# Attention-edge loop of the GATv2 layers: score sums accumulated in PSUM and copied to SBUF once per chunk, with the per-head weighting work redivided between ScalarE and VectorE

A Trainium2 kernel in raw Bass, reviewed for correctness before it was run.

## The reference

~~~python
import numpy as np
import jax
import jax.numpy as jnp
def _softmax(x, axis=-1):
    return jax.nn.softmax(x, axis=axis)
def _gelu(x):
    return jax.nn.gelu(x, approximate=True)
def _silu(x):
    return jax.nn.silu(x)
def _sigmoid(x):
    return jax.nn.sigmoid(x)
def _layernorm(x, axis=-1, eps=1e-05):
    m = jnp.mean(x, axis=axis, keepdims=True)
    v = jnp.var(x, axis=axis, keepdims=True)
    return (x - m) / jnp.sqrt(v + eps)
def _scatter_add(tgt, idx, src, axis=0):
    return tgt.at[idx].add(src)
def _segment_sum(src, seg, n):
    return jax.ops.segment_sum(src, seg, n)
kernel_name = 'mk_gnn_preln_d2_gnn_r16_51bd5f'
def setup_inputs(seed: int=0):
    np.random.seed(seed)
    _w = jnp.asarray
    def _rec_inputs():
        import jax
        import jax.numpy as jnp
        _gk = jax.random.key(seed)
        x = -0.0005121 + 1.001 * jax.random.normal(jax.random.fold_in(_gk, 1), (6250, 128), jnp.float32)
        src = jax.random.randint(jax.random.fold_in(_gk, 2), (100000,), 0, 6250, jnp.int32)
        dst = jnp.minimum((6250 * jax.random.uniform(jax.random.fold_in(_gk, 3), (100000,)) ** 2.0).astype(jnp.int32), 99999)
        _o = jnp.argsort(dst, stable=True)
        src = src[_o]
        dst = dst[_o]
        return (x, src, dst)
    x, src, dst = _rec_inputs()
    def _L0_gnn_setup():
        import jax, jax.numpy as jnp
        import numpy as np
        N = 25000
        E = 25000
        D = 128
        H = 3
        NEG_SLOPE = 0.2
        BN_EPS = 1e-05
        def _gatv2(x, edge_index, Wl, bl, Wr, br, att, bias):
            n = x.shape[0]
            h, d = att.shape
            loops = jnp.arange(n)
            src = jnp.concatenate([edge_index[0], loops])
            dst = jnp.concatenate([edge_index[1], loops])
            xl = (x @ Wl + bl).reshape(n, h, d)
            xr = (x @ Wr + br).reshape(n, h, d)
            e = jax.nn.leaky_relu(xl[src] + xr[dst], NEG_SLOPE)
            score = jnp.einsum('ehd,hd->eh', e, att)
            m = jax.ops.segment_max(score, dst, num_segments=n)
            ex = jnp.exp(score - m[dst])
            denom = jax.ops.segment_sum(ex, dst, num_segments=n)
            alpha = ex / denom[dst]
            out = jax.ops.segment_sum(alpha[:, :, None] * xl[src], dst, num_segments=n)
            return out.reshape(n, h * d) + bias
        def _batchnorm(x, gamma, beta):
            mu = jnp.mean(x, axis=0)
            var = jnp.var(x, axis=0)
            return gamma * (x - mu) * jax.lax.rsqrt(var + BN_EPS) + beta
        key = jax.random.key(seed)
        ks = iter(jax.random.split(key, 32))
        s = 0.1
        p = {}
        p['x'] = jax.random.normal(next(ks), (N, D), jnp.float32)
        p['edge_index'] = jax.random.randint(next(ks), (2, E), 0, N, jnp.int64)
        for i in (1, 2):
            p[f'Wl{i}'] = s * jax.random.normal(next(ks), (D, H * D), jnp.float32)
            p[f'bl{i}'] = jnp.zeros((H * D,), jnp.float32)
            p[f'Wr{i}'] = s * jax.random.normal(next(ks), (D, H * D), jnp.float32)
            p[f'br{i}'] = jnp.zeros((H * D,), jnp.float32)
            p[f'att{i}'] = s * jax.random.normal(next(ks), (H, D), jnp.float32)
            p[f'bc{i}'] = jnp.zeros((H * D,), jnp.float32)
            p[f'g{i}'] = jnp.ones((D,), jnp.float32)
            p[f'be{i}'] = jnp.zeros((D,), jnp.float32)
        p['W1'] = s * jax.random.normal(next(ks), (H * D, D), jnp.float32)
        p['b1'] = jnp.zeros((D,), jnp.float32)
        p['W2'] = s * jax.random.normal(next(ks), (2 * H * D, D), jnp.float32)
        p['b2'] = jnp.zeros((D,), jnp.float32)
        return p
    _L0_gnn_all = _L0_gnn_setup()
    _L0_gnn_in = {k: v for k, v in _L0_gnn_all.items() if k in ('Wl1', 'bl1', 'Wr1', 'br1', 'att1', 'bc1', 'g1', 'be1', 'Wl2', 'bl2', 'Wr2', 'br2', 'att2', 'bc2', 'g2', 'be2', 'W1', 'b1', 'W2', 'b2')}
    del _L0_gnn_all
    def _L1_gnn_setup():
        import jax, jax.numpy as jnp
        import numpy as np
        N_NODES = 3125
        N_EDGES = 50000
        D_MODEL = 128
        N_HEAD = 8
        key = jax.random.key(seed)
        k1, k2, k3, k4, k5 = jax.random.split(key, 5)
        scale = 1.0 / np.sqrt(D_MODEL)
        return {'embeds': jax.random.normal(k1, (N_NODES, D_MODEL), dtype=jnp.float32), 'edge_index': jax.random.randint(k2, (2, N_EDGES), 0, N_NODES, dtype=jnp.int64), 'qTrans': jax.random.normal(k3, (D_MODEL, D_MODEL), dtype=jnp.float32) * scale, 'kTrans': jax.random.normal(k4, (D_MODEL, D_MODEL), dtype=jnp.float32) * scale, 'vTrans': jax.random.normal(k5, (D_MODEL, D_MODEL), dtype=jnp.float32) * scale, 'ln_scale': jnp.ones((D_MODEL,), dtype=jnp.float32), 'ln_bias': jnp.zeros((D_MODEL,), dtype=jnp.float32)}
    _L1_gnn_all = _L1_gnn_setup()
    _L1_gnn_in = {k: v for k, v in _L1_gnn_all.items() if k in ('qTrans', 'kTrans', 'vTrans', 'ln_scale', 'ln_bias')}
    del _L1_gnn_all
    return {'x': x, 'src': src, 'dst': dst, 'L0_gnn_Wl1': _L0_gnn_in['Wl1'], 'L0_gnn_bl1': _L0_gnn_in['bl1'], 'L0_gnn_Wr1': _L0_gnn_in['Wr1'], 'L0_gnn_br1': _L0_gnn_in['br1'], 'L0_gnn_att1': _L0_gnn_in['att1'], 'L0_gnn_bc1': _L0_gnn_in['bc1'], 'L0_gnn_g1': _L0_gnn_in['g1'], 'L0_gnn_be1': _L0_gnn_in['be1'], 'L0_gnn_Wl2': _L0_gnn_in['Wl2'], 'L0_gnn_bl2': _L0_gnn_in['bl2'], 'L0_gnn_Wr2': _L0_gnn_in['Wr2'], 'L0_gnn_br2': _L0_gnn_in['br2'], 'L0_gnn_att2': _L0_gnn_in['att2'], 'L0_gnn_bc2': _L0_gnn_in['bc2'], 'L0_gnn_g2': _L0_gnn_in['g2'], 'L0_gnn_be2': _L0_gnn_in['be2'], 'L0_gnn_W1': _L0_gnn_in['W1'], 'L0_gnn_b1': _L0_gnn_in['b1'], 'L0_gnn_W2': _L0_gnn_in['W2'], 'L0_gnn_b2': _L0_gnn_in['b2'], 'L1_gnn_qTrans': _L1_gnn_in['qTrans'], 'L1_gnn_kTrans': _L1_gnn_in['kTrans'], 'L1_gnn_vTrans': _L1_gnn_in['vTrans'], 'L1_gnn_ln_scale': _L1_gnn_in['ln_scale'], 'L1_gnn_ln_bias': _L1_gnn_in['ln_bias']}
def reference(x, src, dst, L0_gnn_Wl1, L0_gnn_bl1, L0_gnn_Wr1, L0_gnn_br1, L0_gnn_att1, L0_gnn_bc1, L0_gnn_g1, L0_gnn_be1, L0_gnn_Wl2, L0_gnn_bl2, L0_gnn_Wr2, L0_gnn_br2, L0_gnn_att2, L0_gnn_bc2, L0_gnn_g2, L0_gnn_be2, L0_gnn_W1, L0_gnn_b1, L0_gnn_W2, L0_gnn_b2, L1_gnn_qTrans, L1_gnn_kTrans, L1_gnn_vTrans, L1_gnn_ln_scale, L1_gnn_ln_bias):
    import jax
    import jax.numpy as jnp
    def _L0_gnn_ref(x, edge_index, Wl1, bl1, Wr1, br1, att1, bc1, g1, be1, Wl2, bl2, Wr2, br2, att2, bc2, g2, be2, W1, b1, W2, b2):
        import jax, jax.numpy as jnp
        import numpy as np
        N = 25000
        E = 25000
        D = 128
        H = 3
        NEG_SLOPE = 0.2
        BN_EPS = 1e-05
        def _gatv2(x, edge_index, Wl, bl, Wr, br, att, bias):
            n = x.shape[0]
            h, d = att.shape
            loops = jnp.arange(n)
            src = jnp.concatenate([edge_index[0], loops])
            dst = jnp.concatenate([edge_index[1], loops])
            xl = (x @ Wl + bl).reshape(n, h, d)
            xr = (x @ Wr + br).reshape(n, h, d)
            e = jax.nn.leaky_relu(xl[src] + xr[dst], NEG_SLOPE)
            score = jnp.einsum('ehd,hd->eh', e, att)
            m = jax.ops.segment_max(score, dst, num_segments=n)
            ex = jnp.exp(score - m[dst])
            denom = jax.ops.segment_sum(ex, dst, num_segments=n)
            alpha = ex / denom[dst]
            out = jax.ops.segment_sum(alpha[:, :, None] * xl[src], dst, num_segments=n)
            return out.reshape(n, h * d) + bias
        def _batchnorm(x, gamma, beta):
            mu = jnp.mean(x, axis=0)
            var = jnp.var(x, axis=0)
            return gamma * (x - mu) * jax.lax.rsqrt(var + BN_EPS) + beta
        x_in = _gatv2(x, edge_index, Wl1, bl1, Wr1, br1, att1, bc1)
        h = _batchnorm(x_in @ W1 + b1, g1, be1)
        h = jax.nn.relu(h)
        h2 = _gatv2(h, edge_index, Wl2, bl2, Wr2, br2, att2, bc2)
        out = jnp.concatenate([h2, x_in], axis=1) @ W2 + b2
        out = _batchnorm(out, g2, be2)
        return jax.nn.relu(out)
    def _L1_gnn_ref(embeds, edge_index, qTrans, kTrans, vTrans, ln_scale, ln_bias):
        import jax, jax.numpy as jnp
        import numpy as np
        N_NODES = 3125
        N_EDGES = 50000
        D_MODEL = 128
        N_HEAD = 8
        rows = edge_index[0]
        cols = edge_index[1]
        n, d = embeds.shape
        e = rows.shape[0]
        h = N_HEAD
        hd = d // h
        rowEmbeds = embeds[rows]
        colEmbeds = embeds[cols]
        q = (rowEmbeds @ qTrans).reshape(e, h, hd)
        k = (colEmbeds @ kTrans).reshape(e, h, hd)
        v = (colEmbeds @ vTrans).reshape(e, h, hd)
        att = jnp.einsum('ehd,ehd->eh', q, k)
        att = jnp.clip(att, -10.0, 10.0)
        expAtt = jnp.exp(att)
        attNorm = jax.ops.segment_sum(expAtt, rows, num_segments=n)[rows]
        att = expAtt / (attNorm + 1e-08)
        resEdges = (att[:, :, None] * v).reshape(e, d)
        res = jax.ops.segment_sum(resEdges, rows, num_segments=n)
        res = res + embeds
        mu = jnp.mean(res, axis=-1, keepdims=True)
        var = jnp.var(res, axis=-1, keepdims=True)
        out = (res - mu) * jax.lax.rsqrt(var + 1e-06) * ln_scale + ln_bias
        return out
    edge_index = jnp.stack([src, dst])
    h = jnp.maximum(_layernorm(x, axis=-1), 0.0)
    x = x + _L0_gnn_ref(h, edge_index, L0_gnn_Wl1, L0_gnn_bl1, L0_gnn_Wr1, L0_gnn_br1, L0_gnn_att1, L0_gnn_bc1, L0_gnn_g1, L0_gnn_be1, L0_gnn_Wl2, L0_gnn_bl2, L0_gnn_Wr2, L0_gnn_br2, L0_gnn_att2, L0_gnn_bc2, L0_gnn_g2, L0_gnn_be2, L0_gnn_W1, L0_gnn_b1, L0_gnn_W2, L0_gnn_b2)
    h = jnp.maximum(_layernorm(x, axis=-1), 0.0)
    x = x + _L1_gnn_ref(h, edge_index, L1_gnn_qTrans, L1_gnn_kTrans, L1_gnn_vTrans, L1_gnn_ln_scale, L1_gnn_ln_bias)
    return x
_drawn_inputs = setup_inputs
def setup_inputs(seed=0):
    import zlib
    import numpy as np
    out = dict(_drawn_inputs(seed))
    spreads = {'L0_gnn_bl1': (0.0, 0.39),
     'L0_gnn_br1': (0.0, 0.342),
     'L0_gnn_bc1': (0.0, 0.8),
     'L0_gnn_g1': (1.0, 0.2),
     'L0_gnn_be1': (0.0, 0.1),
     'L0_gnn_bl2': (0.0, 0.581),
     'L0_gnn_br2': (0.0, 0.531),
     'L0_gnn_bc2': (0.0, 0.8),
     'L0_gnn_g2': (1.0, 0.2),
     'L0_gnn_be2': (0.0, 0.1),
     'L0_gnn_b1': (0.0, 0.8),
     'L0_gnn_b2': (0.0, 0.8),
     'L1_gnn_ln_scale': (1.0, 0.2),
     'L1_gnn_ln_bias': (0.0, 0.1)}
    factors = {}
    for name, (base, spread) in spreads.items():
        noise = np.random.default_rng([zlib.crc32(name.encode()), seed]).standard_normal(out[name].shape)
        drawn = base * np.exp(spread * noise) if base else spread * noise
        out[name] = jnp.asarray(drawn.astype(out[name].dtype))
    for name, factor in factors.items():
        out[name] = (out[name] * factor).astype(out[name].dtype)
    return out
~~~

## The kernel before

This version passed the check below.

Parts that the change does not touch are left out, as marked.

~~~python
from contextlib import ExitStack
import concourse.bass as bass
from concourse import mybir
F32 = mybir.dt.float32
BF16 = mybir.dt.bfloat16
F16 = mybir.dt.float16
I32 = mybir.dt.int32
ALU = mybir.AluOpType
ACT = mybir.ActivationFunctionType
AX_X = mybir.AxisListType.X
PE, DVE = mybir.EngineType.PE, mybir.EngineType.DVE
ds = bass.ds
P = 128
N, D = 6250, 128
E = 100000
H = 3
HD = H * D
DW = D + 2
HE = H * DW
NB = -(-N // P)
NPAD = NB * P
TAIL = N - (NB - 1) * P
EC = 125
COLS = E // EC
CU = 8
RROWS = COLS // CU
DEEP = 16
MOVE = 8
PAD_KEY = 16384
SLOTROW = 1024
TG = SLOTROW // P
TILES = P * TG
SLOTS = TILES * P
G = 4
GS = 2
GROUPS = -(-((E + N + NB * (GS * P - 1)) // (GS * P)) // 16) * 16
T_DST = GROUPS * GS
CT = 16
CG = CT // GS
CROW = CT + 1
CR = H * CROW
SPARE = NB * HE
MIDDLE = T_DST * P // 2
T_SRC = -(-((E + NB * (P - 1)) // P) // (2 * G)) * 2 * G
assert max(T_DST, T_SRC) <= TILES and GROUPS <= 512
BLOCK_BITS = 6
assert NB <= 1 << BLOCK_BITS and G * BLOCK_BITS <= 24 and TILES % G == 0
LH = 8
KV = 2 * D
VW = D + LH
BIG = 3.0e38
SLOPE = 0.2
NODE_W = max((NB + 1) * HE, 2 * NPAD + NB * VW)
WORK_W = 14200
# ... lines 55 to 99 left out
class Core:
    def __init__(self, nc, ctx):
        self.nc, self.ctx = nc, ctx
        def sb(name, shape, dt):
            return ctx.enter_context(nc.sbuf_tensor(name, shape, dt))
# ... lines 105 to 128 left out
        self.psum = ctx.enter_context(nc.psum_tensor("bank", [P, 8 * 512], F32))
        self.bank = [self.psum[:, i * 512:(i + 1) * 512] for i in range(8)]
        def dram(name, shape, dt):
            return nc.dram_tensor(name, shape, dt, kind="Internal").ap()
# ... lines 133 to 143 left out
    def sem(self, name):
        s = self.nc.alloc_semaphore(name)
        self.passing.append(s)
        return s
    def gather_sem(self, name):
        return self.ctx.enter_context(self.nc.semaphore(name))
    def recycle(self):
# ... lines 151 to 155 left out
        for s in self.passing:
            self.nc.release_semaphore(s)
# ... lines 158 to 195 left out
def sort_by_dst(k, io, beside):
    nc = k.nc
    cut = Carver(k.node)
    HALF = CU // 2
# ... lines 200 to 207 left out
    CLASSES = 2 * HALF
# ... lines 209 to 216 left out
    W = HALF * NB
# ... lines 218 to 235 left out
    with nc.Block() as block:
# ... lines 237 to 244 left out
        def _(dve):
# ... lines 246 to 253 left out
            for n, name in enumerate(("dst", "src")):
                for half in range(2):
                    dve.wait_ge(turned, 2 * n + half + 1)
                    dst = key[name].rearrange("p (r g) -> p g r", g=CU)[:, 4 * half:4 * half + 4, :]
                    do(nc.vector.tensor_copy(dst, k.bank[2 * n + half][0:EC, 0:4 * RROWS].rearrange("p (g r) -> p g r", g=4)))
# ... lines 259 to 267 left out
        def _(pe):
            for n, name in enumerate(("dst", "src")):
                pe.wait_ge(rows_ready, n + 1)
                for half in range(2):
                    for g in range(4):
                        c = (4 * half + g) * EC
                        last = nc.tensor.transpose(k.bank[2 * n + half][0:EC, g * RROWS:(g + 1) * RROWS],
                                                   rows[name][:, c:c + EC], k.ident[0:RROWS, 0:RROWS])
                    last.then_inc(turned, 1)
    oh_ready = [k.sem(f"h_ready{s}") for s in range(2)]
    oh_free, blank = [k.sem(f"h_free{s}") for s in range(2)], k.sem("h_blank")
    counts = k.bank[0][:, 0:2 * W]
    halves = COLS // HALF
    HU = 8
# ... lines 282 to 313 left out
    with nc.Block() as block:
        @block.vector
        def _(dve):
# ... lines 317 to 324 left out
            do(nc.vector.memset(middle_row, float(MIDDLE)))
            dve.wait_ge(summed, 1)
            block_tiles(k, do, k.bank[1][:, 0:NB], tot_i, tiles_f, tend, tbase, blk_f, blk_i, junk, GS)
            nc.vector.tensor_copy(blk_i, blk_f).then_inc(blk_ready, 1)
# ... lines 329 to 341 left out
        def _(pe):
            pe.wait_ge(cnt_ready, 1)
            nc.tensor.matmul(k.bank[1][:, 0:NB], k.ones[:, :], cnt, start=True, stop=True)
            nc.tensor.matmul(k.bank[2][:, 0:NB], k.upper[:, :], cnt, start=True, stop=True).then_inc(summed, 1)
        @block.sync
        def _(sp):
# ... lines 348 to 364 left out
    R = CU
    with nc.Block() as block:
# ... lines 367 to 383 left out
        def _(act):
            def round_table(j, s):
# ... lines 386 to 388 left out
                else:
                    act.wait_ge(inited, s + 1)
                nc.scalar.copy(coarse[s % 2], run[s % 2]).then_inc(coarse_set, 1)
            def keep_rows(j, s):
                h = R * j + s
                act.wait_ge(matched, h + 1)
                if later(h, 2):
                    act.wait_ge(looked, h - 1)
                nc.scalar.copy(oh_lo[s % 2].rearrange("p u m -> p (u m)"), flip[s % 2]).then_inc(lo_set, 1)
            def mark_earlier(j, s):
                h = R * j + s
# ... lines 400 to 539 left out
class SortBySrc:
# ... lines 541 to 575 left out
    def count(self, act):
        for b in range(NB):
            if b >= 2:
                act.wait_ge(self.counted, b - 1)
            self.one_hot(act, b, b, self.oh[b % 2], accum_out=self.lane[:, b:b + 1]).then_inc(self.counted, 1)
    def on_scalar(self, act, read, steps):
        act.wait_ge(read, steps)
# ... lines 583 to 589 left out
    def on_vector(self, dve):
        k, nc, rank = self.k, self.k.nc, self.rank
        do = Order(dve, self.order)
        dve.wait_ge(self.summed, 1)
        block_tiles(k, do, k.bank[2][:, 0:NB], self.tot_i, self.tiles_f, self.tend, self.tbase, self.blk_f, self.blk_i,
                    self.junk)
# ... lines 596 to 610 left out
    def on_tensor(self, pe):
# ... lines 612 to 614 left out
        nc.tensor.matmul(k.bank[2][0:EC, NB:2 * NB], k.upper[0:EC, 0:EC], self.lane, start=True,
                         stop=True).then_inc(self.summed, 1)
        for b in range(NB):
            pe.wait_ge(self.term_ready, b + 1)
# ... lines 619 to 627 left out
    def permute(self):
# ... lines 629 to 639 left out
        def on_vector(dve):
# ... lines 641 to 683 left out
            for n, row in enumerate(rows):
                t = min(P, T_SRC - n * P)
                dve.wait_ge(turned, n // 4 + 1)
                nc.vector.tensor_copy(row[0:t, :], k.bank[4 + n // 4][0:t, n % 4 * P:(n % 4 + 1) * P]).then_inc(rows_set, 1)
        def on_tensor(pe):
# ... lines 689 to 704 left out
            for n in range(len(rows)):
# ... lines 706 to 708 left out
                if n % 4 == 3 or n == len(rows) - 1:
                    last.then_inc(turned, 1)
        def on_scalar(act):
            def scale(j, s, c):
# ... lines 713 to 729 left out
def slot_tables(k, rec, block_dram, gathered, key, tag):
# ... lines 731 to 748 left out
    with nc.Block() as block:
# ... lines 750 to 766 left out
        def _(dve):
# ... lines 768 to 813 left out
            for n, col in enumerate((k.gather_col, k.lo_col)):
                for half, (g0, g1) in enumerate(((0, 4), (4, TG))):
                    dve.wait_ge(turned, 2 * n + half + 1)
                    out = col[:, :].rearrange("p (t g) -> p g t", g=TG)[:, g0:g1, :]
                    ps = k.bank[2 * n + half][:, 0:(g1 - g0) * P].rearrange("p (g t) -> p g t", t=P)
                    do(nc.vector.tensor_copy(out, ps))
        @block.tensor
        def _(pe):
            pe.wait_ge(rows_ready, 1)
            for n, rows in enumerate((node_f, lo_f)):
                for half, (g0, g1) in enumerate(((0, 4), (4, TG))):
                    for g in range(g0, g1):
                        last = nc.tensor.transpose(k.bank[2 * n + half][:, (g - g0) * P:(g - g0 + 1) * P],
                                                   rows[:, g * P:(g + 1) * P], k.ident[:, :])
                    last.then_inc(turned, 1)
            pe.wait_ge(stay_set, 1)
            nc.tensor.matmul(k.bank[4][:, 0:GROUPS], k.ones[0:1, :], stay, start=True, stop=True).then_inc(spread, 1)
# ... lines 831 to 861 left out
def norm_parts(k, work, x, rows, scratch, load, tag):
# ... lines 863 to 875 left out
    def on_scalar(act):
# ... lines 877 to 881 left out
        def relu(j, s):
            if reused(j):
                act.wait_ge(turned[s], j)
            nc.scalar.activation(stage[s], rows[:, ds((2 * j + s) * P, P)], ACT.Relu).then_inc(staged[s], 1)
        pipeline(act, NB, [(0, relu)])
    def on_tensor(pe):
        def turn(j, s):
            pe.wait_ge(staged[s], j + 1)
            if reused(j):
                pe.wait_ge(kept[s], j)
            nc.tensor.transpose(k.bank[s][:, 0:P], stage[s], k.ident[:, :]).then_inc(turned[s], 1)
        pipeline(pe, NB, [(0, turn)])
    def on_vector(dve):
# ... lines 895 to 900 left out
        def keep(j, s):
            dve.wait_ge(turned[s], j + 1)
            nc.vector.tensor_copy(k.hT[:, ds((2 * j + s) * P, P)], k.bank[s][:, 0:P]).then_inc(kept[s], 1)
        pipeline(dve, NB, [(0, keep)])
# ... lines 905 to 911 left out
def table_parts(k, gathered_w, local_ws, gather_w, local_w, table, local, bias_rows, att, tag, relu=None):
# ... lines 913 to 917 left out
    out = [cut(gather_w) for _ in range(2)]
    att_bc = cut(HD) if att is not None else None
    loaded, order, weights_set = k.sem(f"w{tag}_loaded"), k.sem(f"w{tag}_order"), k.sem(f"w{tag}_weights")
    names = ("staged", "done", "copied", "kept", "stored")
# ... lines 922 to 924 left out
    def on_sync(sp):
        for at, group in ((0, gathered_w), (gather_w, local_ws)):
            for v in group:
                if att is None:
                    sp.dma_start(w[:, at:at + v.shape[1]], v).then_inc(loaded, 16)
                else:
                    sp.dma_start(by_head(w[:, at:at + HE])[:, :, 0:D], v.rearrange("p (h d) -> p h d", h=H)
                                 ).then_inc(loaded, 16)
# ... lines 933 to 955 left out
    def on_scalar(act):
        def take(j, s):
# ... lines 958 to 960 left out
            if relu is None:
                nc.scalar.copy(stage[s], rows).then_inc(staged[s], 1)
            else:
                nc.scalar.activation(stage[s], rows, ACT.Relu, bias=relu[1], scale=relu[0]).then_inc(staged[s], 1)
        def copy(j, s):
            act.wait_ge(done[s], j + 1)
            if reused(j):
                act.wait_ge(stored[s], 16 * j)
            nc.scalar.copy(out[s], k.bank[s][:, 0:gather_w]).then_inc(copied[s], 1)
        pipeline(act, NB, [(1, take), (0, copy)])
    def on_vector(dve):
        do = Order(dve, order)
# ... lines 973 to 983 left out
        def keep(j, s):
            dve.wait_ge(done[s], j + 1)
            to = local[:, ds((2 * j + s) * local_w, local_w)]
            if bias_rows:
                nc.vector.tensor_tensor(to, k.bank[2 + s][:, 0:local_w], bias[0], ALU.add).then_inc(kept[s], 1)
            else:
                nc.vector.tensor_copy(to, k.bank[2 + s][:, 0:local_w]).then_inc(kept[s], 1)
        pipeline(dve, NB, [(0, keep)])
    return on_sync, on_scalar, on_tensor, on_vector
def node_tables(k, *parts):
    on_sync, on_scalar, on_tensor, on_vector = table_parts(k, *parts)
    with k.nc.Block() as block:
        block.sync(on_sync)
        block.scalar(on_scalar)
        block.tensor(on_tensor)
        block.vector(on_vector)
def gat_edges(k, att, tag):
    nc = k.nc
    groups, U = GROUPS, 2 * CG
    V = 4
    W = GS * HE
    cut = Carver(k.wide)
    ring = cut(U * W)
    ring4 = ring.rearrange("p (t h w) -> p t h w", h=H, w=DW)
    z = [cut(W) for _ in range(V)]
    pick = [cut(2 * GS * P) for _ in range(2)]
    place = [cut(GS * P) for _ in range(2)]
    lo_bc = [cut(GS * P, BF16) for _ in range(2)]
    index = [cut(CT, I32) for _ in range(2)]
    att_w = cut(HE)
    score = [cut(CR) for _ in range(2)]
    gate = [cut(4 * P, F32, CR) for _ in range(2)]
    rowgate = [cut(2 * CR, F32, 1) for _ in range(2)]
    fwd, bwd, local, peak, shift, ex = (cut(P, F32, CR) for _ in range(6))
    ends, cfwd, cbwd = cut(CR + 1, F32, 1), cut(CR + 1, F32, 1), cut(CR + 1, F32, 1)
    drop, fade = cut(H, F32, 1), cut(H, F32, 1)
    first = [cut(1) for _ in range(2)]
    fade_col = [cut(H) for _ in range(2)]
    pair = [k.psum[:, s * 1024:(s + 1) * 1024].rearrange("p (u c) -> p u c", u=GS) for s in range(2)]
    sums_in = [k.bank[4 + s][:, 0:HE] for s in range(2)]
    rows_in = k.bank[6][0:CR, 0:P]
    ends_in = [k.bank[6][0:1, 128 + 64 * d:128 + 64 * d + CR] for d in range(2)]
    init_in = [k.bank[6][0:CR, 256 + d:257 + d] for d in range(2)]
    cols_in = k.bank[7][:, 0:CR]
    fade_in = k.bank[7][:, 64:64 + H]
    by_chunk = lambda v: v.rearrange("o (h t) -> o h t", t=CROW)
    gathered = [k.gather_sem(f"a{tag}_gathered{s}") for s in range(U)]
    index_set, lo_ready, gate_set = ([k.sem(f"a{tag}_{n}{s}") for s in range(2)] for n in ("index", "lo", "gate"))
    names = ("loaded", "order", "preset", "picked", "looked", "added", "weighed", "reduced", "placed", "weighted",
             "byvec", "summed", "acced", "fixed")
    (loaded, order, preset, picked, looked, added, weighed, reduced, placed, weighted, byvec, summed, acced,
     fixed) = (k.sem(f"a{tag}_{n}") for n in names)
    names = ("turned", "scanned", "endsT", "seq", "carried", "carryT", "m1", "dropped", "m2", "shifted", "exped", "back",
             "weights", "faded", "lane", "dimmed")
    (turned, scanned, endsT, seq_set, carried, carryT, m1_set, dropped, m2_set, shifted, exped, back, weights, faded,
     lane_set, dimmed) = (k.sem(f"a{tag}_{n}") for n in names)
    def chunk(j, s):
        return 2 * j + s // CG
    with nc.Block() as block:
        @block.gpsimd
        def _(pool):
            def gather(j, s):
                g = U * j + s
                pool.wait_ge(index_set[s // CG], 16 * j + 16)
                if reused(j):
                    pool.wait_ge(summed, g - U + 1)
                pool.nop(nofuse=True)
                for u in range(GS):
                    at = s * W + u * HE
                    n = s % CG * GS + u
                    pool.indirect_dma_start(ring[:, at:at + HE], None, k.xl,
                                            bass.IndirectOffsetOnAxis(ap=index[s // CG][:, n:n + 1], axis=0)
                                            ).then_inc(gathered[s], 16)
            pipeline(pool, groups, [(0, gather)], U)
        @block.sync
        def _(sp):
            sp.dma_start(by_head(att_w)[:, :, 0:D], att.rearrange("h d -> (h d)").partition_broadcast(P)
                         .rearrange("p (h d) -> p h d", h=H)).then_inc(loaded, 16)
            sp.wait_ge(preset, 1)
            def load_index(j, s):
                if s % CG:
                    return
                if reused(j):
                    for n in range(s, s + CG):
                        sp.wait_ge(gathered[n], 16 * GS * j)
# ... lines 1069 to 1079 left out
            def load_gates(j, s):
                if s % CG:
                    return
                n = s // CG
                if reused(j):
                    sp.wait_ge(shifted, chunk(j, s) - 1)
                    sp.nop(nofuse=True)
                for h in range(H):
                    sp.dma_start(gate[n][h * CROW:h * CROW + CT, :], k.gates[ds(chunk(j, s) * CT, CT), :]
                                 ).then_inc(gate_set[n], 16)
                    for d in range(2):
                        at = d * CR + h * CROW + 1 - d
                        sp.dma_start(rowgate[n][0:1, at:at + CT], k.rowgates[d:d + 1, ds(chunk(j, s) * CT, CT)]
                                     ).then_inc(gate_set[n], 16)
            pipeline(sp, groups, [(12, load_index), (8, load_keys), (0, load_gates)], U)
        @block.tensor
        def _(pe):
            def look(j, s):
                g = U * j + s
                if s % 2 == 0:
                    pe.wait_ge(picked, CG * j + s // 2 + 1)
                if later(g, 2):
                    pe.wait_ge(added, g - 1)
                columns = k.nc.values_load_multi_w_load_instructions(
                    k.from_col[0:1, ds(g, 1)], engines=(PE,), min_val=0, max_val=(NB - 1) * HE,
                    skip_runtime_bounds_check_because="every block was limited to NB - 1 before it was multiplied")[1]
                for u in range(GS):
                    c = (s % 2 * GS + u) * P
                    last = nc.tensor.matmul(pair[s % 2][:, u, 0:HE], pick[s // 2 % 2][:, c:c + P],
                                            k.node[:, ds(columns[0], HE)], start=True, stop=True)
                last.then_inc(looked, 1)
            def sums(j, s):
                g = U * j + s
                pe.wait_ge(placed, g + 1)
                pe.wait_ge(weighted, g + 1)
                pe.wait_ge(byvec, CG * j + s // 2 + 1)
                if later(g, 2):
                    pe.wait_ge(acced, g - 1)
                for u in range(GS):
                    at = s * W + u * HE
                    last = nc.tensor.matmul(sums_in[s % 2], place[s % 2][:, u * P:(u + 1) * P], ring[:, at:at + HE],
                                            start=u == 0, stop=u == GS - 1)
                last.then_inc(summed, 1)
            def turn(j, s):
                if s % CG != CG - 1:
                    return
                c = chunk(j, s)
                pe.wait_ge(reduced, U * j + s + 1)
                if later(c):
                    pe.wait_ge(shifted, c)
                pe.nop(nofuse=True)
                nc.tensor.transpose(rows_in, score[s // CG], k.ident[:, :]).then_inc(turned, 1)
            def turn_ends(j, s):
                if s % CG != CG - 1:
                    return
                pe.wait_ge(scanned, chunk(j, s) + 1)
                pe.nop(nofuse=True)
                nc.tensor.transpose(ends_in[0], fwd[:, P - 1:P], k.ident[0:CR, 0:CR])
                nc.tensor.transpose(ends_in[1], bwd[:, 0:1], k.ident[0:CR, 0:CR]).then_inc(endsT, 1)
            def turn_carry(j, s):
                if s % CG != CG - 1:
                    return
                pe.wait_ge(carried, chunk(j, s) + 1)
                pe.nop(nofuse=True)
                nc.tensor.transpose(init_in[0], cfwd[:, 0:CR], k.ident[0:1, 0:1])
                nc.tensor.transpose(init_in[1], cbwd[:, 1:CR + 1], k.ident[0:1, 0:1]).then_inc(carryT, 1)
            def turn_back(j, s):
                if s % CG != CG - 1:
                    return
                c = chunk(j, s)
                pe.wait_ge(exped, c + 1)
                if later(c):
                    pe.wait_ge(weights, c)
                pe.nop(nofuse=True)
                nc.tensor.transpose(cols_in, ex, k.ident[0:CR, 0:CR])
                nc.tensor.matmul(fade_in, k.ones[0:1, :], fade, start=True, stop=True).then_inc(back, 1)
            pipeline(pe, groups, [(-2, turn), (2, look), (-2, turn_ends), (-12, sums), (-2, turn_carry), (-3, turn_back)], U)
        @block.scalar
        def _(act):
            def exps(j, s):
                if s % CG != CG - 1:
                    return
                c = chunk(j, s)
                act.wait_ge(shifted, c + 1)
                act.wait_ge(dropped, c + 1)
                if later(c):
                    act.wait_ge(back, c)
                nc.scalar.activation(ex, shift, ACT.Exp)
                nc.scalar.activation(fade, drop, ACT.Exp).then_inc(exped, 1)
            def weight(j, s):
                act.wait_ge(weights, chunk(j, s) + 1)
                for u in range(GS):
                    for h in range(H - 1 if s % 2 == 0 else H):
                        row = ring4[:, s * GS + u, h, :]
                        last = nc.scalar.activation(row[:, 0:D], row[:, 0:D], ACT.Copy, scale=row[:, D:D + 1])
                last.then_inc(weighted, 1)
            def reduce(j, s):
                g = U * j + s
                c = chunk(j, s)
                act.wait_ge(weighed, g + 1)
                if s % CG == 0:
                    if later(c, 2):
                        act.wait_ge(turned, c - 1)
                    else:
                        act.wait_ge(preset, 1)
                for u in range(GS):
                    for h in range(H):
                        at = z[s % V][:, u * HE + h * DW:u * HE + (h + 1) * DW]
                        to = h * CROW + s % CG * GS + u
                        last = nc.scalar.activation(at, at, ACT.Copy, accum_out=score[s // CG][:, to:to + 1])
                last.then_inc(reduced, 1)
            pipeline(act, groups, [(-3, exps), (-11, weight), (0, reduce)], U)
        @block.vector
        def _(dve):
            do = Order(dve, order)
            spare = k.node[:, SPARE:SPARE + HE]
            do(nc.vector.memset(spare, 0.0))
            for n in range(2):
                do(nc.vector.memset(score[n], 0.0))
                do(nc.vector.memset(gate[n], 0.0))
                do(nc.vector.memset(rowgate[n], -BIG))
            do(nc.vector.memset(ends, 0.0))
            do(nc.vector.memset(cfwd, -BIG))
            nc.vector.memset(cbwd, 0.0).then_inc(preset, 1)
            dve.wait_ge(preset, 1)
            dve.wait_ge(loaded, 16)
            do(nc.vector.tensor_scalar(by_head(att_w)[:, :, 0:D], by_head(att_w)[:, :, 0:D], 1.0 - SLOPE, None, ALU.mult))
            do(nc.vector.memset(by_head(att_w)[:, :, D:D + 1], SLOPE))
            do(nc.vector.memset(by_head(att_w)[:, :, D + 1:D + 2], -SLOPE))
            def picks(j, s):
                if s % 2:
                    return
                g = U * j + s
                dve.wait_ge(lo_ready[s // 2 % 2], 16 * (4 * j + s // 4) + 16)
                if later(g, 4):
                    dve.wait_ge(looked, g - 2)
                nc.vector.tensor_scalar(pick[s // 2 % 2], lo_bc[s // 2 % 2], k.part_f[:, 0:1], None, ALU.is_equal
                                        ).then_inc(picked, 1)
            def first_lane(j, s):
                if s % CG:
                    return
                dve.wait_ge(picked, CG * j + s // 2 + 1)
                nc.vector.tensor_copy(first[s // CG], pick[s // 2 % 2][:, 0:1]).then_inc(lane_set, 1)
            def add(j, s):
                g = U * j + s
                dve.wait_ge(gathered[s], 16 * GS * j + 16 * GS)
                dve.wait_ge(looked, g + 1)
                if later(g, V):
                    dve.wait_ge(reduced, g - V + 1)
                nc.vector.tensor_tensor(z[s % V].rearrange("p (u e) -> p u e", u=GS), pair[s % 2][:, :, 0:HE],
                                        ring[:, s * W:(s + 1) * W].rearrange("p (u e) -> p u e", u=GS), ALU.add
                                        ).then_inc(added, 1)
            def weigh(j, s):
                g = U * j + s
                dve.wait_ge(added, g + 1)
                zu = z[s % V].rearrange("p (u e) -> p u e", u=GS)
                nc.vector.scalar_tensor_tensor(out=zu, in0=zu, scalar=0.0, in1=att_w.unsqueeze(1).to_broadcast([P, GS, HE]),
                                               op0=ALU.max, op1=ALU.mult).then_inc(weighed, 1)
            def places(j, s):
                g = U * j + s
                if later(g, 2):
                    dve.wait_ge(summed, g - 1)
                key_rows(k, place[s % 2], k.lo_col, g * GS, GS).then_inc(placed, 1)
            def weight(j, s):
                if s % 2:
                    return
                dve.wait_ge(weights, chunk(j, s) + 1)
                rows = ring4[:, s * GS:(s + 1) * GS, H - 1, :]
                nc.vector.tensor_tensor(rows[:, :, 0:D], rows[:, :, 0:D], rows[:, :, D:D + 1].to_broadcast([P, GS, D]),
                                        ALU.mult).then_inc(byvec, 1)
            into = []
            def add_up(j, s):
                g = U * j + s
                at_start = not later(g)
                if s % 4 == 3 or at_start:
                    n = 3 if at_start else 4 if not isinstance(g, int) or g + 4 <= groups else groups - g
                    into[:] = [None] * at_start + list(k.nc.values_load_multi_w_load_instructions(
                        k.into_col[0:1, ds(g, n)], engines=(DVE,), min_val=0, max_val=SPARE,
                        skip_runtime_bounds_check_because="a column of a block or of the spare block")[1])
                to = into[(s - 3) % 4]
                dve.wait_ge(summed, g + 1)
                if later(g):
                    dve.wait_ge(acced, g)
                if s % CG == 0:
                    dve.wait_ge(faded, chunk(j, s) + 1)
                    for h in range(H):
                        last = nc.vector.scalar_tensor_tensor(
                            out=k.node[:, h * DW:][:, ds(to, DW)], in0=spare[:, h * DW:(h + 1) * DW],
                            scalar=fade_col[s // CG][:, h:h + 1], in1=sums_in[s % 2][:, h * DW:(h + 1) * DW],
                            op0=ALU.mult, op1=ALU.add)
                else:
                    last = nc.vector.scalar_tensor_tensor(
                        out=k.node[:, ds(to, HE)], in0=spare, scalar=k.stays[:, ds(g, 1)], in1=sums_in[s % 2],
                        op0=ALU.mult, op1=ALU.add)
                last.then_inc(acced, 1)
            def scans(j, s):
                if s % CG != CG - 1:
                    return
                n = s // CG
                dve.wait_ge(turned, chunk(j, s) + 1)
                dve.wait_ge(gate_set[n], 16 * 9 * j + 16 * 9)
                nc.vector.tensor_tensor_scan(fwd, gate[n][:, 0:P], rows_in, -BIG, ALU.add, ALU.max)
                nc.vector.tensor_tensor_scan(bwd[:, ::-1], gate[n][:, 2 * P:3 * P][:, ::-1], rows_in[:, ::-1], -BIG, ALU.add,
                                             ALU.max).then_inc(scanned, 1)
            def sequence(j, s):
# ... lines 1285 to 1288 left out
                nc.vector.tensor_tensor(local, fwd, bwd, ALU.max)
                nc.vector.tensor_copy(by_chunk(ends[:, 0:CR])[:, :, 0:1], by_chunk(cfwd[:, 0:CR])[:, :, CT:CT + 1])
                dve.wait_ge(endsT, c + 1)
                nc.vector.tensor_copy(by_chunk(ends[:, 1:CR + 1])[:, :, 0:CT], by_chunk(ends_in[0])[:, :, 0:CT]
                                      ).then_inc(seq_set, 1)
            def carry(j, s):
# ... lines 1295 to 1297 left out
                dve.wait_ge(seq_set, chunk(j, s) + 1)
                nc.vector.tensor_tensor_scan(cfwd[:, 0:CR], rowgate[n][:, 0:CR], ends[:, 0:CR], -BIG, ALU.add, ALU.max)
                nc.vector.tensor_tensor_scan(cbwd[:, 0:CR][:, ::-1], rowgate[n][:, CR:2 * CR][:, ::-1], ends_in[1][:, ::-1],
                                             -BIG, ALU.add, ALU.max).then_inc(carried, 1)
            def spread_fwd(j, s):
# ... lines 1303 to 1305 left out
                dve.wait_ge(carried, c + 1)
                nc.vector.scalar_tensor_tensor(out=drop, in0=by_chunk(ends[:, 0:CR])[:, :, 0], scalar=gate[n][0:1, 0:1],
                                               in1=by_chunk(cbwd[:, 0:CR])[:, :, 0], op0=ALU.subtract, op1=ALU.subtract
                                               ).then_inc(fixed, 1)
                dve.wait_ge(carryT, c + 1)
                nc.vector.scalar_tensor_tensor(out=peak, in0=gate[n][:, P:2 * P], scalar=init_in[0], in1=local,
                                               op0=ALU.add, op1=ALU.max).then_inc(m1_set, 1)
            def spread_bwd(j, s):
                if s % CG != CG - 1:
                    return
                n, c = s // CG, chunk(j, s)
                dve.wait_ge(fixed, c + 1)
                nc.vector.tensor_scalar(drop, drop, 0.0, None, ALU.min).then_inc(dropped, 1)
                dve.wait_ge(m1_set, c + 1)
# ... lines 1320 to 1348 left out
def node_layer(k, row_biases, mats, outs, tag):
    nc = k.nc
    cut = Carver(k.work)
    M = len(mats)
# ... lines 1353 to 1363 left out
    with nc.Block() as block:
# ... lines 1365 to 1373 left out
        def _(pe):
            pe.wait_ge(loaded, 16 * n_loads)
            def turn(j, s):
# ... lines 1377 to 1379 left out
                for h in range(H):
                    last = nc.tensor.transpose(k.bank[s][:, h * P:(h + 1) * P], rows[s][:, h * P:(h + 1) * P], k.ident[:, :])
                last.then_inc(turned[s], 1)
            def products(j, s):
                pe.wait_ge(copied[s], j + 1)
# ... lines 1385 to 1393 left out
        def _(act):
            def copy(j, s):
                act.wait_ge(turned[s], j + 1)
                if reused(j):
                    act.wait_ge(done[s], j)
                nc.scalar.copy(turned_rows[s], k.bank[s][:, 0:HD]).then_inc(copied[s], 1)
            pipeline(act, NB, [(0, copy)])
        @block.vector
        def _(dve):
# ... lines 1403 to 1408 left out
            def biased(j, s):
                if reused(j):
                    dve.wait_ge(turned[s], j)
                b = 2 * j + s
                for h in range(H):
# ... lines 1414 to 1431 left out
def batch_norm(k, y, gamma, beta, scale, shift, tag, early=None):
    nc = k.nc
    cut = Carver(k.work[:, 0:400])
    CH = 250
# ... lines 1436 to 1479 left out
def residual_tables(k, io, scale, shift, x_loaded, h, q_area):
# ... lines 1481 to 1494 left out
    with nc.Block() as block:
# ... lines 1496 to 1506 left out
        def _(act):
            for b in range(NB):
                if b >= 4:
                    act.wait_ge(turned, b - 3)
                nc.scalar.activation(stage[b % 4], k.y2[:, at(b)], ACT.Relu, bias=shift, scale=scale).then_inc(staged, 1)
            act.wait_ge(var_set, 1)
            nc.scalar.activation(rstd, rstd, ACT.Sqrt).then_inc(rooted, 1)
            act.wait_ge(shifted, 1)
            for t in range(NB + 3):
# ... lines 1516 to 1519 left out
                if b >= 0:
                    act.wait_ge(done, b + 1)
                    if b >= 4:
                        act.wait_ge(stored[b % 4], 16 * (b // 4))
                    nc.scalar.copy(out[b % 4], k.bank[2 + b % 3][:, 0:KV]).then_inc(copied, 1)
        @block.tensor
        def _(pe):
            for b in range(NB):
                pe.wait_ge(staged, b + 1)
                if b >= 4:
                    pe.wait_ge(kept, b - 3)
                nc.tensor.transpose(k.bank[b % 4][:, 0:P], stage[b % 4], k.ident[:, :]).then_inc(turned, 1)
            pe.wait_ge(weights, 48)
            for t in range(NB + 2):
# ... lines 1534 to 1548 left out
        def _(dve):
            do = Order(dve, order)
            dve.wait_ge(x_loaded, 32)
            for t in range(NB + 2):
                if t < NB:
                    dve.wait_ge(turned, t + 1)
                    nc.vector.tensor_tensor(k.y2[:, at(t)], k.bank[t % 4][:, 0:P], k.hT[:, at(t)], ALU.add).then_inc(kept, 1)
                if 0 <= t - 1 < NB:
# ... lines 1557 to 1581 left out
def edge_attention(k, q_area, acc):
    nc = k.nc
    groups = T_SRC // G
    U, B = 8, 8
# ... lines 1586 to 1603 left out
    with nc.Block() as block:
# ... lines 1605 to 1629 left out
        def _(pe):
# ... lines 1631 to 1641 left out
            def sums(j, s):
# ... lines 1643 to 1646 left out
                for u in range(G):
                    last = nc.tensor.matmul(total[s % 2][u], place[s % 2][:, u * P:(u + 1) * P],
                                            wv[s % 2][:, u * VW:(u + 1) * VW], start=True, stop=True)
                last.then_inc(summed, 1)
            pipeline(pe, groups, [(5, look), (1, sums)], U)
        @block.scalar
        def _(act):
            def weights(j, s):
                g = U * j + s
                act.wait_ge(clipped, g + 1)
                if later(g, 2):
                    act.wait_ge(summed, g - 1)
                nc.scalar.activation(w4[s % 2][:, :, D:VW], att[s % 2].rearrange("p (u h) -> p u h", u=G),
                                     ACT.Exp).then_inc(exped, 1)
# ... lines 1661 to 1673 left out
        def _(dve):
# ... lines 1675 to 1700 left out
            def places(j, s, g):
                if later(g, 2):
                    dve.wait_ge(summed, g - 1)
                key_rows(k, place[s % 2], k.lo_src, snapped(dve, g * G), G)
            def weigh(j, s, g):
# ... lines 1706 to 1711 left out
            def find_columns(j, s, g):
                if s % 4 == 0:
                    columns[:] = tile_columns(k, DVE, acc_col, g * G, 4 * G, VW)
                dve.wait_ge(summed, g + 1)
            def add(u):
                def fn(j, s, g):
                    if u > 0 or later(g):
                        dve.wait_ge(added, g * G + u)
                    to = acc[:, ds(columns[s % 4 * G + u], VW)]
                    nc.vector.tensor_tensor(to, to, total[s % 2][u], ALU.add).then_inc(added, 1)
                return fn
            pipeline(dve, groups, [(3, multiply), (0, find_columns), (0, add(0)), (3, reduce), (0, add(1)),
                                   (2, places), (0, add(2)), (3, clip), (0, add(3)), (2, weigh)], U, True)
def finish(k, io, acc, h, x, scratch):
    nc = k.nc
    cut = Carver(k.work)
    CB = 7
# ... lines 1729 to 1789 left out
def program(nc, io):
    with ExitStack() as ctx:
        k = Core(nc, ctx)
        g = {n: io[f"L0_gnn_{n}"] for n in ("bl1", "bc1", "g1", "be1", "bl2", "bc2", "g2", "be2", "W1", "b1", "W2", "b2")}
        scale = ctx.enter_context(nc.sbuf_tensor("bn_scale", [P, 1], F32))
        shift = ctx.enter_context(nc.sbuf_tensor("bn_shift", [P, 1], F32))
# ... lines 1796 to 1812 left out
_INS = ["x", "src", "dst"] + [f"L0_gnn_{n}" for n in (
    "Wl1", "bl1", "Wr1", "br1", "att1", "bc1", "g1", "be1", "Wl2", "bl2", "Wr2", "br2", "att2", "bc2", "g2", "be2",
    "W1", "b1", "W2", "b2")] + [f"L1_gnn_{n}" for n in ("qTrans", "kTrans", "vTrans", "ln_scale", "ln_bias")]
def kernel(**inputs):
# ... lines 1817 to 1821 left out
    for name in _INS:
        a = np.ascontiguousarray(inputs[name])
        arrays[f"in_{name}"] = a
        io[name] = nc.dram_tensor(f"in_{name}", a.shape, mybir.dt.from_np(a.dtype), kind="ExternalInput").ap()
    io["out"] = nc.dram_tensor("out_0", (N, D), F32, kind="ExternalOutput").ap()
# ... lines 1827 to 1830 left out
~~~

## The change

The per-edge score sums that ScalarE produces through `accum_out` now go to two PSUM areas, where its small writes are cheaper, and one copy per chunk brings the 51 columns back to SBUF for the transpose. A new semaphore `scored` tells TensorE that a chunk's scores are in SBUF and lets the PSUM area be used again. The saved ScalarE time pays for moving half of VectorE's share of the third head's weighting to ScalarE, so VectorE does it for every fourth group instead of every second.

~~~diff
--- before.py
+++ after.py
@@ -1023,17 +1023,18 @@
     sums_in = [k.bank[4 + s][:, 0:HE] for s in range(2)]
     rows_in = k.bank[6][0:CR, 0:P]
     ends_in = [k.bank[6][0:1, 128 + 64 * d:128 + 64 * d + CR] for d in range(2)]
     init_in = [k.bank[6][0:CR, 256 + d:257 + d] for d in range(2)]
+    score_in = [k.bank[7][:, 128 + 64 * n:128 + 64 * n + CR] for n in range(2)]
     cols_in = k.bank[7][:, 0:CR]
     fade_in = k.bank[7][:, 64:64 + H]
     by_chunk = lambda v: v.rearrange("o (h t) -> o h t", t=CROW)
     gathered = [k.gather_sem(f"a{tag}_gathered{s}") for s in range(U)]
     index_set, lo_ready, gate_set = ([k.sem(f"a{tag}_{n}{s}") for s in range(2)] for n in ("index", "lo", "gate"))
     names = ("loaded", "order", "preset", "picked", "looked", "added", "weighed", "reduced", "placed", "weighted",
-             "byvec", "summed", "acced", "fixed")
+             "byvec", "summed", "acced", "fixed", "scored")
     (loaded, order, preset, picked, looked, added, weighed, reduced, placed, weighted, byvec, summed, acced,
-     fixed) = (k.sem(f"a{tag}_{n}") for n in names)
+     fixed, scored) = (k.sem(f"a{tag}_{n}") for n in names)
     names = ("turned", "scanned", "endsT", "seq", "carried", "carryT", "m1", "dropped", "m2", "shifted", "exped", "back",
              "weights", "faded", "lane", "dimmed")
     (turned, scanned, endsT, seq_set, carried, carryT, m1_set, dropped, m2_set, shifted, exped, back, weights, faded,
      lane_set, dimmed) = (k.sem(f"a{tag}_{n}") for n in names)
@@ -1111,9 +1112,9 @@
             def sums(j, s):
                 g = U * j + s
                 pe.wait_ge(placed, g + 1)
                 pe.wait_ge(weighted, g + 1)
-                pe.wait_ge(byvec, CG * j + s // 2 + 1)
+                pe.wait_ge(byvec, CG // 2 * j + s // 4 + 1)
                 if later(g, 2):
                     pe.wait_ge(acced, g - 1)
                 for u in range(GS):
                     at = s * W + u * HE
@@ -1123,9 +1124,9 @@
             def turn(j, s):
                 if s % CG != CG - 1:
                     return
                 c = chunk(j, s)
-                pe.wait_ge(reduced, U * j + s + 1)
+                pe.wait_ge(scored, c + 1)
                 if later(c):
                     pe.wait_ge(shifted, c)
                 pe.nop(nofuse=True)
                 nc.tensor.transpose(rows_in, score[s // CG], k.ident[:, :]).then_inc(turned, 1)
@@ -1168,9 +1169,9 @@
                 nc.scalar.activation(fade, drop, ACT.Exp).then_inc(exped, 1)
             def weight(j, s):
                 act.wait_ge(weights, chunk(j, s) + 1)
                 for u in range(GS):
-                    for h in range(H - 1 if s % 2 == 0 else H):
+                    for h in range(H - 1 if s % 4 == 0 else H):
                         row = ring4[:, s * GS + u, h, :]
                         last = nc.scalar.activation(row[:, 0:D], row[:, 0:D], ACT.Copy, scale=row[:, D:D + 1])
                 last.then_inc(weighted, 1)
             def reduce(j, s):
@@ -1178,25 +1179,30 @@
                 c = chunk(j, s)
                 act.wait_ge(weighed, g + 1)
                 if s % CG == 0:
                     if later(c, 2):
-                        act.wait_ge(turned, c - 1)
+                        act.wait_ge(scored, c - 1)
                     else:
                         act.wait_ge(preset, 1)
                 for u in range(GS):
                     for h in range(H):
                         at = z[s % V][:, u * HE + h * DW:u * HE + (h + 1) * DW]
                         to = h * CROW + s % CG * GS + u
-                        last = nc.scalar.activation(at, at, ACT.Copy, accum_out=score[s // CG][:, to:to + 1])
+                        last = nc.scalar.activation(at, at, ACT.Copy, accum_out=score_in[s // CG][:, to:to + 1])
                 last.then_inc(reduced, 1)
+                if s % CG == CG - 1:
+                    act.wait_ge(reduced, g + 1)
+                    if later(c, 2):
+                        act.wait_ge(turned, c - 1)
+                    nc.scalar.copy(score[s // CG], score_in[s // CG]).then_inc(scored, 1)
             pipeline(act, groups, [(-3, exps), (-11, weight), (0, reduce)], U)
         @block.vector
         def _(dve):
             do = Order(dve, order)
             spare = k.node[:, SPARE:SPARE + HE]
             do(nc.vector.memset(spare, 0.0))
             for n in range(2):
-                do(nc.vector.memset(score[n], 0.0))
+                do(nc.vector.memset(score_in[n], 0.0))
                 do(nc.vector.memset(gate[n], 0.0))
                 do(nc.vector.memset(rowgate[n], -BIG))
             do(nc.vector.memset(ends, 0.0))
             do(nc.vector.memset(cfwd, -BIG))
@@ -1240,9 +1246,9 @@
                 if later(g, 2):
                     dve.wait_ge(summed, g - 1)
                 key_rows(k, place[s % 2], k.lo_col, g * GS, GS).then_inc(placed, 1)
             def weight(j, s):
-                if s % 2:
+                if s % 4:
                     return
                 dve.wait_ge(weights, chunk(j, s) + 1)
                 rows = ring4[:, s * GS:(s + 1) * GS, H - 1, :]
                 nc.vector.tensor_tensor(rows[:, :, 0:D], rows[:, :, 0:D], rows[:, :, D:D + 1].to_broadcast([P, GS, D]),
~~~

## The check

The check is the build for the chip, then a run in the instruction-level simulator with its race detector on. The run must end, and the outputs must be finite and agree with the reference within bounds. The ways it can end:

A. it passes
B. a data race: two accesses to the same memory (SBUF, PSUM or DRAM) that nothing orders, a PSUM bank conflict among them
C. a semaphore race: a wait that different increments can meet, or an increment or clear that is not ordered with a wait and can change what the wait sees
D. deadlock or hang: instructions wait on each other for ever, whether the build finds the cycle, the simulator stops, or the run times out
E. NaN or inf turns up in an output or on the way
F. wrong values: finite, but they differ from the reference by more than the check allows
G. a read of memory that was never written or still holds another tile's data, or an access out of bounds
H. the build refuses the kernel: no space, an operand or instruction that the hardware rules do not allow, or a check of the builder such as low-precision accumulation
I. the chip stops the program with an error

## The review, before the run

**PSUM bank 7: least trust.** `score_in` takes columns 128–178 and 192–242 of `k.bank[7]`. `cols_in` (0–50) and `fade_in` (64–66) are in the same bank. No bytes overlap, but all four areas except `cols_in`'s unused columns span the same 128 partitions. The Trainium skill's PSUM page says that two engines touching one bank and quadrant at once collide, even on disjoint columns, so ordering must be by bank.

The bank's users are now:
- TensorE writes `cols_in` and `fade_in` in `turn_back`, after `exped`.
- VectorE reads them after `back`; that code is among the lines left out.
- ScalarE writes `score_in` in every `reduce` and reads it in the new copy.

Before the change ScalarE never touched bank 7 in this loop. On bank 7 the old waits (`exped`, `back`, `weights`) only had to order TensorE against VectorE.

**Tracing chunk 0 (CG = 8, U = 16).** ScalarE runs `[(-3, exps), (-11, weight), (0, reduce)]`.
- At step 10 it issues `exps` for group 7, which raises `exped` to 1. No weighting is due yet. It then issues `reduce(10)`, which belongs to chunk 1 and writes `score_in[1]` in bank 7.
- TensorE's `turn_back` for group 7 waits `exped >= 1`, then transposes into `cols_in` and multiplies into `fade_in`, also in bank 7.
- `reduce(10)` waits only for `weighed >= 11`. Since 10 % 8 = 2, it skips the `scored`/`preset` branch. It waits for neither `back` nor `weights`.

Reduces up to group 9 precede `exps` on ScalarE, so `exped` covers them; `reduce(10)` is not covered. The next ScalarE wait on this chain is `act.wait_ge(weights, chunk(j, s) + 1)`, in `weight(0)` at step 11, which comes after `reduce(10)`.

An accidental order would need VectorE to read `cols_in` of chunk 0 before it issues `weigh(10)`. VectorE's pipeline line is not shown. However, the skews put `reduce(10)` between `exps` and the first use of the weights, so that ScalarE has work while TensorE and VectorE finish the chunk. The same pattern recurs in every chunk but the last, at group 8c+10, in both GAT layers. VectorE's read of `cols_in` has the same exposure against that `reduce`.

Elsewhere, `permute` signals per whole bank: it raises `turned` only after the last transpose into each bank. That discipline is missing for `score_in`.

**Reuse of `score_in`.** `act.wait_ge(scored, c - 1)` means the copy of chunk c-2 has finished. The copy itself waits `reduced >= g + 1`, so the accumulator writes have landed. Safe by address.

**Reuse of `score`.** The copy waits `turned >= c - 1`, so the transpose of chunk c-2 is done. `turn` waits `scored >= c + 1`, with one increment per chunk. Safe.

**`byvec`.** VectorE now increments it at s = 0, 4, 8, 12, four per trip. `CG // 2 * j + s // 4 + 1` gives 4j+1 to 4j+4. Matches. ScalarE takes all three heads unless `s % 4 == 0`, when VectorE takes head 2; every row is scaled once.

**Deadlock.** `turned >= c - 1` concerns a chunk two back, whose `turn` is already possible. `scored` for chunk c is issued at ScalarE step 8c+7, and `turn` runs at TensorE step 8c+9. No cycle found.

**Uninitialised reads.** The `memset` of `score_in[n]` covers all 51 columns, including the three spare ones, and `preset` precedes the first reduce of both areas. `start=True` clears written bits over the bank, not data, so zeros and partial scores survive. The copy fills all of `score`.

**Legality and numerics.** PSUM writes are fp32 from ScalarE, which the PSUM page allows. The values are unchanged. One more semaphore brings this loop to about 53.

Chances: A 14, B 76, C 2, D 2, E 1, F 1, G 1, H 2, I 1.

Forecast: B.

## The result

The version failed with a data race.

~~~text
PsumBankConflict: PSUM bank conflict (core 0): PE WRITE(bank) and the earlier Activation WRITE(bank) both use PSUM bank 7, partitions 0-31, and nothing orders them: the earlier instruction is Activation instruction #2614 and engine PE is only synchronized with Activation instructions through #2608. Two engines may not access one 2048-byte PSUM bank within the same 32-partition quadrant at the same time, reads included and whether or not their bytes overlap (here partitions 0-127 on Activation and 0-127 on PE): the bank is one single-ported RAM per partition and the hardware does not arbitrate. On trn2 the NEFF runs to completion and NRT reports TRAINIUM_NC_ERROR_TYPE_PSUM_COLLISION (NRT_EXEC_COMPLETED_WITH_ERR, code 1004), a colliding read can return corrupted data and a colliding Activation or DVE write is mostly dropped; measured for every pairing of a PE write, an Activation read or write and a DVE read or write in one block, clean across quadrants and across banks. Order the two with a semaphore wait, or put them on different banks. (neuron-cc's scheduler fences such pairs, in a pass concourse does not run; Tile serializes the accesses to each PSUM bank.)
Prior Instruction I-10944 : ACT Activation out=[dt.float32@feat_area_set+20962:[[26744, 128], [1, 130]], dt.float32@bank_set+3815:[[4096, 128], [1, 1]]] in=[dt.float32@feat_area_set+20962:[[26744, 128], [1, 130]], 0, 1, 0] func=ActivationFunctionType.Copy  update:S[a1_reduced]++1
Current Instruction I-9633 :  PE Matmult out=[dt.float32@bank_set+3584:[[4096, 128], [1, 51]]] in=[dt.float32@ident_set:[[128, 51], [1, 51]], dt.float32@feat_area_set+26312:[[26744, 51], [1, 128]]] start_tensor_calc=True stop_tensor_calc=True is_transpose=True tile_size=(64, 128) tile_position=(0, 0) 
~~~

## The repair

A later version passed the same check. Against the failing version:

~~~diff
--- before.py
+++ after.py
@@ -1019,20 +1019,20 @@
     drop, fade = cut(H, F32, 1), cut(H, F32, 1)
     first = [cut(1) for _ in range(2)]
     fade_col = [cut(H) for _ in range(2)]
     pair = [k.psum[:, s * 1024:(s + 1) * 1024].rearrange("p (u c) -> p u c", u=GS) for s in range(2)]
     sums_in = [k.bank[4 + s][:, 0:HE] for s in range(2)]
     rows_in = k.bank[6][0:CR, 0:P]
     ends_in = [k.bank[6][0:1, 128 + 64 * d:128 + 64 * d + CR] for d in range(2)]
     init_in = [k.bank[6][0:CR, 256 + d:257 + d] for d in range(2)]
     score_in = [k.bank[7][:, 128 + 64 * n:128 + 64 * n + CR] for n in range(2)]
-    cols_in = k.bank[7][:, 0:CR]
-    fade_in = k.bank[7][:, 64:64 + H]
+    cols_in = k.bank[6][:, 384:384 + CR]
+    fade_in = k.bank[6][:, 448:448 + H]
     by_chunk = lambda v: v.rearrange("o (h t) -> o h t", t=CROW)
     gathered = [k.gather_sem(f"a{tag}_gathered{s}") for s in range(U)]
     index_set, lo_ready, gate_set = ([k.sem(f"a{tag}_{n}{s}") for s in range(2)] for n in ("index", "lo", "gate"))
     names = ("loaded", "order", "preset", "picked", "looked", "added", "weighed", "reduced", "placed", "weighted",
              "byvec", "summed", "acced", "fixed", "scored")
     (loaded, order, preset, picked, looked, added, weighed, reduced, placed, weighted, byvec, summed, acced,
      fixed, scored) = (k.sem(f"a{tag}_{n}") for n in names)
     names = ("turned", "scanned", "endsT", "seq", "carried", "carryT", "m1", "dropped", "m2", "shifted", "exped", "back",
              "weights", "faded", "lane", "dimmed")
@@ -1122,18 +1122,20 @@
                                             start=u == 0, stop=u == GS - 1)
                 last.then_inc(summed, 1)
             def turn(j, s):
                 if s % CG != CG - 1:
                     return
                 c = chunk(j, s)
                 pe.wait_ge(scored, c + 1)
                 if later(c):
                     pe.wait_ge(shifted, c)
+                    pe.nop(nofuse=True)
+                    pe.wait_ge(dimmed, c)
                 pe.nop(nofuse=True)
                 nc.tensor.transpose(rows_in, score[s // CG], k.ident[:, :]).then_inc(turned, 1)
             def turn_ends(j, s):
                 if s % CG != CG - 1:
                     return
                 pe.wait_ge(scanned, chunk(j, s) + 1)
                 pe.nop(nofuse=True)
                 nc.tensor.transpose(ends_in[0], fwd[:, P - 1:P], k.ident[0:CR, 0:CR])
                 nc.tensor.transpose(ends_in[1], bwd[:, 0:1], k.ident[0:CR, 0:CR]).then_inc(endsT, 1)
~~~

## Which parts matter

Each of these was run through the same check:

- only the part of the repair at lines 1028 to 1029 (from `cols_in = k.bank[7][:, 0:CR]`) of the failing version: passed the check
- only the part of the repair at lines 1131 to 1131 (from `pe.nop(nofuse=True)`) of the failing version: failed with a data race, as before

## Why

**Fault.** The change puts ScalarE's accumulator outputs in `score_in = [k.bank[7][:, 128 + 64 * n:128 + 64 * n + CR] for n in range(2)]`. It leaves `cols_in = k.bank[7][:, 0:CR]` and `fade_in` in the same bank. The columns are disjoint, but the bank and its 32-partition quadrants are shared. No wait was added between TensorE's writes in `turn_back` and ScalarE's writes in `reduce`.

**Reading the message.**
- The PE write starts at `bank_set+3584`. That is 7 × 512, so bank 7, column 0, with 51 columns and `is_transpose=True`. This is `nc.tensor.transpose(cols_in, ex, k.ident[0:CR, 0:CR])`.
- The Activation write is at `bank_set+3815`, which is column 231 of bank 7, or 192 + 39: column 39 of `score_in[1]`.
- With `to = h * CROW + s % CG * GS + u` and CROW = 17, 39 = 2·17 + 2·2 + 1. So h = 2, s % CG = 2 and u = 1. Index 1 of `score_in` means s // CG = 1, hence s = 10. It is the last of that `reduce`'s six activations, which agrees with `update:S[a1_reduced]++1`.

**Order of events.** ScalarE runs `[(-3, exps), (-11, weight), (0, reduce)]`. At step 10 it issues `exps` for group 7, whose second activation raises `exped`, and then `reduce` for group 10. TensorE's `turn_back` for group 7 waits for `exped` and, in later chunks, `weights` of the chunk before. `exped` covers ScalarE only up to that second exponential.

The message says the same: synchronized through #2608, conflict with #2614. The gap of 6 equals GS × H activations. In a later trip, `weight` for group 16j − 1 would put six more activations between the two, so the gap fits the first trip, provided the numbers count engine instructions. In the other direction, `reduce(10)` waits only for `weighed`.

**Repair.** Moving `cols_in` and `fade_in` to bank 6, columns 384–434 and 448–450, passed the check alone. It is a cure by layout. As far as the printed code shows, bank 7 is left in this loop to ScalarE, after VectorE's initial `memset`, which `preset` orders before the first `reduce` of either area. Bank 6 is written by TensorE and read by VectorE; the visible ScalarE code does not touch it. The new columns overlap neither `rows_in` (0–127), `ends_in` (up to 242) nor `init_in` (256–257), and no group accumulates there.

The added `pe.nop(nofuse=True)` and `pe.wait_ge(dimmed, c)` in `turn` failed as before when run alone, so they do not remove this race. They constrain the next chunk's `rows_in` write in the bank that now also holds `cols_in` and `fade_in`. The move passed without them, so the check did not need them. A likely reason is the existing chain: `turn` waits for `scored`, which follows `reduced`, which follows `weighed` on VectorE. VectorE's reads of the two areas are among the lines left out, so this is not settled.

The changed `byvec` counts and the new split of the weighting stay in the passing version and have nothing to do with the failure.

**Not settled.** The message reports one conflict. Whether VectorE's reads of `cols_in` and `fade_in` also race with `reduce`, as the layout suggests, is not shown. Keeping the layout and making `reduce` wait for those reads instead is not run.

## On a chip

It can do harm. The Trainium skill's PSUM page says that accesses by two engines to one bank and quadrant at the same time are not arbitrated: the run ends with status 1004, and a colliding ScalarE write is mostly dropped, here a column of edge scores. Whether the six small accumulator writes really coincide with the two short TensorE writes depends on timing that nothing shown measures.

## The review in hindsight

The review was right in cause, place and letter. The step that decided it was to order by bank although "No bytes overlap", and then to walk ScalarE's skews: at step 10 `exps` for group 7 raises `exped`, and `reduce(10)` follows with no wait for `back` or `weights`. The message confirms that pair: column 231 of bank 7 decodes to s = 10, and TensorE was synchronized only up to six activations earlier.

The other closures (`byvec`, `scored`, `turned`, the `memset`) agree with the passing repair, which keeps all of that code.

Small flaws remain. The sentence "all four areas except `cols_in`'s unused columns span the same 128 partitions" is garbled: all four areas simply span 128 partitions. The statement that VectorE's read "has the same exposure" concerns lines left out, and the run does not show it. The same holds for "in both GAT layers": the message names only `a1`.

## What to carry to other kernels

When an output moves from SBUF into PSUM, list every engine that uses the chosen bank and look for a semaphore between each pair, because disjoint columns do not separate them. In a skewed pipeline, count which later groups' instructions an engine issues after the increment that another engine waits for: those are not covered. Grouping the areas by the engines that use them, so that the newcomer has a bank to itself, can remove the need for new waits; here that move alone passed, while the added wait alone did not. The areas moved out still have to be checked, by bank, against every user of the bank they go to.
